# A change to a kernel

A Trainium2 kernel in raw Bass. Each change is traced through the code before it is run; then its result is given, and at the end why.

## The inputs

From the reference program:

~~~python
kernel_name = 'mk_xattn_ffn_d1_seqx_r4_72a2ea'
~~~

The reference program's inputs, by name, type and shape:

~~~text
x: float32 [32, 128, 256]
ctx_1024: float32 [32, 128, 256]
L0_xattn_igate_kernel: float32 [768, 4]
L0_xattn_igate_bias: float32 [4]
L0_xattn_fgate_kernel: float32 [768, 4]
L0_xattn_fgate_bias: float32 [4]
L0_xattn_outnorm_scale: float32 [256]
L0_ffn_router_w: float32 [8, 256]
L0_ffn_w1: float32 [8, 256, 1024]
L0_ffn_w2: float32 [8, 1024, 256]
~~~

## The kernel

This version passes the check below. Parts that the changes do not touch are left out, as marked.

~~~python
from contextlib import ExitStack
import numpy as np
import concourse.bass as bass
from concourse import mybir
ALU = mybir.AluOpType
ACT = mybir.ActivationFunctionType
AX = mybir.AxisListType
F32, F16, BF16 = mybir.dt.float32, mybir.dt.float16, mybir.dt.bfloat16
I32, U8 = mybir.dt.int32, mybir.dt.uint8
P = 128
NB, S, D = 32, 128, 256
NH, DH = 4, 64
NE, HID = 8, 1024
G = 4
NG = NB // G
NT = NB * S
CK = D // P
MK = HID // P
R = G * NH
GC = 3 * NH
ROW = D + 4
REGION = NT + P
# ... lines 23 to 25 left out
LAST = NG - 1
# ... lines 27 to 29 left out
XR, XT, HR, YO, RW = 3, 2, 3, 3, 6
SPARE = NE * REGION
WSCALE = 16.0
W1, W2 = CK * HID, MK * D
# ... lines 34 to 42 stand in the diff
C_EBASE = C_W8 + NE
C_FULL = C_EBASE + NE
# ... lines 45 to 48 left out
C_LA = C_TOK + NB
C_LB = C_LA + 1
C_MM = C_LB + 1
# ... lines 52 to 60 left out
def after(eng, sem, value):
    if value <= 0:
        return
    eng.wait_ge(sem, value)
def tile_of(step, slot):
    return PER * (step - 2) + slot - LAG
def build(nc, x, ctx_n, ctx_t, gate_w_in, gate_b_in, gamma, rw_t, w1, w2, cf, cb, pad_rows, out):
    with ExitStack() as stack:
# ... lines 69 to 74 left out
        rows = nc.dram_tensor("rows", (SPARE + P, ROW), F32, kind="Internal").ap()
        cst = sb("cst", [P, C_F32])
        cbf = sb("cbf", [P, C_BF], BF16)
        ident = cst[:, C_IDENT:C_IDENT + P]
# ... lines 79 to 112 left out
        at = sb("at", [P, G, 32])
        ms = sb("ms", [P, P])
        lA = sb("lA", [P, P])
        rM = sb("rM", [P, NH, P])
        mm_ = sb("mm", [P, G, NH])
# ... lines 118 to 176 left out
        A0, A1, A2, SB, H0, H1, YB, XB = bank
        HB = [H0, H1]
        DB = [A0, A1, A2, A2]
        KB = [A0, A1]
# ... lines 181 to 186 stand in the diff
        SF = SB[:, 0:G * GC]
        CS = SB[:, 64:64 + R]
        LG = SB[:, 96:96 + G * NE]
        RK = SB[:, 128:128 + G * NE]
        CN = SB[:, 160:160 + NE]
        s_cst = sem("constants_loaded")
        s_cbf = sem("half_constants_loaded")
# ... lines 194 to 197 left out
        s_spare = sem("spare_rows_stored")
        s_w = [sem(f"weights_loaded{i}") for i in range(2 * NE)]
        s_wh = sem("weights_high")
        s_wl = sem("weights_low")
# ... lines 202 to 205 left out
        s_bn1 = sem("x_stats")
        s_mv1 = sem("x_mean_var")
        s_ve1 = sem("x_var_eps")
        s_rs1 = sem("x_rstd")
        s_nm1 = sem("x_shift")
        s_xn = sem("x_normed")
        s_tq = sem("q_transposed")
        s_qk = sem("q_copied")
        s_gt = sem("gates_summed")
        s_gb = sem("gates_biased")
# ... lines 216 to 222 left out
        s_lt = sem("gate_decay_transposed")
        s_scan = sem("gate_cummax")
        s_lA = sem("gate_rows_left")
        s_rM = sem("gate_rows_right")
        s_mt = sem("gate_max_transposed")
        s_mm = sem("gate_max_token")
# ... lines 229 to 235 left out
        s_u = sem("pv_copied")
        s_sq = sem("pv_squared")
        s_ss = sem("pv_sumsq")
        s_n = sem("normaliser_steps")
        s_hrs = sem("head_rstd")
        s_hn = sem("head_scaled")
        s_tg = sem("head_gamma")
        s_x1 = sem("x1_ready")
        s_x1o = sem("x1_stored")
        s_bn2 = sem("x1_stats")
        s_mv2 = sem("x1_mean_var")
        s_ve2 = sem("x1_var_eps")
        s_rs2 = sem("x1_rstd")
        s_nm2 = sem("x1_shift")
        s_xn2 = sem("x1_normed")
        s_rt = sem("x1n_transposed")
        s_rTc = sem("x1n_T_copied")
        s_lg = sem("logits_ready")
        s_lgc = sem("logits_copied")
# ... lines 255 to 258 left out
        s_e21 = sem("router_exp")
# ... lines 260 to 286 left out
        NM = 4
        NL = 18
# ... lines 289 to 295 stand in the diff
        def live(i):
            return 0 <= i < TILES
# ... lines 298 to 303 left out
        def _(sp):
            def load_x(g):
                after(sp, s_tq, 2 * g)
                sp.dma_start(xin[:, :, :], x[:, G * g:G * (g + 1), :]).then_inc(s_x, 16)
            def load_x_again(g):
                after(sp, s_x1o, 16 * g)
                after(sp, s_xn2, 2 * g)
                sp.dma_start(xres[:, :, :], x[:, G * g:G * (g + 1), :]).then_inc(s_xa, 16)
            def load_k(g):
                after(sp, s_kq, 2 * (g - 1))
                sp.dma_start(kT[g % 2][:, :, :, :], ctx_t[:, G * g:G * (g + 1)]).then_inc(s_k[g % 2], 16)
            def load_c(g):
                after(sp, s_vc, g)
                sp.dma_start(ctn[:, :, :], ctx_n[:, G * g:G * (g + 1)]).then_inc(s_c, 16)
            def load_w(half):
                e = half // 2
                if half % 2 == 0:
                    sp.dma_start(first_stage(e).rearrange("p (c n) -> p c n", c=CK),
                                 w1[e].rearrange("(c p) n -> p c n", p=P)).then_inc(s_w[half], 16)
                else:
                    sp.dma_start(second_stage(e).rearrange("p (m n) -> p m n", m=MK),
                                 w2[e].rearrange("(m p) n -> p m n", p=P)).then_inc(s_w[half], 16)
            def store_x1(g):
                sp.wait_ge(s_x1, g + 1)
                sp.dma_start(out[g * G * P:(g + 1) * G * P, :].rearrange("(b p) d -> p b d", p=P),
                             xres[:, :, :]).then_inc(s_x1o, 16)
            def load_rows(i):
                if i % PER == 0 and i <= PER * (LAST - 1):
                    sp.wait_ge(s_tab, 2 * (i // PER + 1))
                    sp.wait_ge(s_sc, 16 * 2 * G * (i // PER + 2))
                if i == PER * (LAST - 1):
                    sp.wait_ge(s_pad, 16 * NE)
                    sp.wait_ge(s_spare, 16 * 2)
# ... lines 337 to 339 left out
                sp.dma_start(xrow[i % XR][:, :], rows[bass.ds(r, P), :]).then_inc(s_xr[i % XR], 16)
            def pad_rows_of(e):
                r = sp.value_load(padr[0:1, e:e + 1], min_val=e * REGION, max_val=e * REGION + NT)
                sp.dma_start(rows[bass.ds(r, P), :], pad_rows).then_inc(s_pad, 16)
            load_x(0)
            sp.dma_start(cst[:, :], cf).then_inc(s_cst, 16)
            sp.dma_start(gate_w[:, :, :], gate_w_in).then_inc(s_gw, 16)
            load_k(0)
            sp.dma_start(gate_b[:, :, :], gate_b_in).then_inc(s_cst, 16)
            sp.dma_start(cbf[:, :], cb.bitcast(BF16)).then_inc(s_cbf, 16)
# ... lines 350 to 378 stand in the diff
                    if live(i + 2):
                        if i + 2 == PER * (LAST - 1):
                            sp.wait_ge(s_pr, 1)
# ... lines 382 to 392 stand in the diff
            steps(step)
            sp.wait_ge(s_oa, 16 * TILES)
            sp.wait_ge(s_x1o, 16 * NG)
        @block.tensor
        def _(pe):
            pe.wait_ge(s_cst, N_CST)
            pe.wait_ge(s_gws, 1)
# ... lines 400 to 406 stand in the diff
                else:
                    after(pe, s_scan, g)
                    after(pe, s_lA, g)
# ... lines 410 to 421 stand in the diff
                    for j in range(2 * CK):
                        left = qT[g % 2][:, b, j, :] if j < CK else kT[g % 2][:, b, j - CK, :]
                        mm = pe.matmul(SF[:, b * GC:(b + 1) * GC], left, gate_w[:, j, :],
                                       start=(j == 0), stop=(j == 2 * CK - 1))
                mm.then_inc(s_gt, 1)
            def cumsum(g):
                pe.wait_ge(s_lf, g + 1)
                pe.wait_ge(s_gb, g + 1)
                after(pe, s_sa, g - 1)
                after(pe, s_tb, NL * (g - 3) + 1)
# ... lines 432 to 454 stand in the diff
                    pe.matmul(DB[b][:, :].rearrange("p (h n) -> p h n", h=NH), cbf[:, B_IDENT:B_IDENT + P], mask,
                              start=True, stop=False)
                for b in few:
                    r0 = 32 * b
                    pe.matmul(DB[b][:, :], lA[r0:r0 + 32, :], rM[r0:r0 + 32, :, :],
                              start=False, stop=True).then_inc(s_d, 1)
            def scores(g, h):
# ... lines 462 to 464 left out
                for b2 in range(2):
                    b = 2 * h + b2
                    for hp in range(2):
                        for par in range(2):
                            rows_ = slice(DH * par, DH * par + DH)
                            o = KB[par][:, (2 * b2 + hp) * P:(2 * b2 + hp + 1) * P]
                            mm = pe.matmul(o, kT[g % 2][rows_, b, hp, :], qT[g % 2][rows_, b, hp, :],
                                           start=True, stop=True)
                mm.then_inc(s_kq, 1)
            def values(g, b):
# ... lines 475 to 478 left out
                if b == 3:
                    pe.wait_ge(s_u, 4 * g + 1)
                    pe.wait_ge(s_sq, 4 * g + 1)
                for h4 in range(NH):
                    c0 = (2 * (b % 2) + h4 // 2) * P
                    mm = pe.matmul(VB[b][:, h4 * (DH + 1):(h4 + 1) * (DH + 1)],
                                   ct[b // 2][:, h4 % 2, c0:c0 + P], vt[:, b, h4, :], start=True, stop=True)
                mm.then_inc(s_pv, 1)
            def router_turn(g, h):
# ... lines 488 to 507 stand in the diff
                        mm = pe.matmul(LG[:, b * NE:(b + 1) * NE], rT[:, b, j, :], rwT[:, j, :],
                                       start=(j == 0), stop=(j == CK - 1))
# ... lines 510 to 516 stand in the diff
                    mm = pe.matmul(RK[:, n * NE:], ones_h, q[:, 0:G - n, :], start=False,
                                   stop=(n == G - 1), skip_group_check=True)
                mm.then_inc(s_rank, 1)
            def counts(g):
# ... lines 521 to 526 stand in the diff
                for j in range(CK):
                    mm = pe.transpose(XP[:, j * P:(j + 1) * P], xrow[i % XR][:, j * P:(j + 1) * P], ident)
                mm.then_inc(s_xtp, 1)
# ... lines 530 to 536 left out
            def weights(i, at, n):
                return wbytes[:, bass.ds(experts[i] * EXPERT + 2 * at, 2 * n)].bitcast(F16)
            def hidden(i, a):
                if a == 0:
# ... lines 541 to 546 stand in the diff
                    pe.wait_ge(s_xth, i + 1)
                    pe.wait_ge(s_xtc, i + 1)
                after(pe, s_gf, 2 * (i - 1) + a + 1)
                after(pe, s_gh, 2 * (i - 1) + a + 1)
                for m4 in range(4):
                    m = 4 * a + m4
                    o = HB[a][:, m4 * P:(m4 + 1) * P]
                    for c in range(CK):
# ... lines 555 to 558 left out
                        mm = pe.matmul(o, lo, xT[i % XT][:, c, :], start=False, stop=(c == CK - 1))
                mm.then_inc(s_h, 1)
            def output(i, a):
# ... lines 562 to 566 left out
                for m4 in range(4):
                    w = 2 * W1 + (4 * a + m4) * 2 * D
# ... lines 569 to 578 stand in the diff
                    if r > 0:
                        counts(r)
# ... lines 581 to 622 left out
        def _(act):
            act.preload_act_table_set("natural_log_exp_and_others")
            act.wait_ge(s_cst, N_CST)
            def x_norm(g, h):
                if h == 0:
                    act.wait_ge(s_nm1, g + 1)
                for b in range(2 * h, 2 * h + 2):
                    ins = act.activation(xin[:, b, :], xin[:, b, :], ACT.Identity, bias=nm1[:, b:b + 1],
                                         scale=rs1[:, b:b + 1])
                if h == 1:
                    ins.then_inc(s_xn, 1)
            def turned(g, h):
                act.wait_ge(s_tq, 2 * g + h + 1)
                if h == 0:
# ... lines 637 to 643 stand in the diff
                act.activation(ga[:, :, :], gsb[:, :, NH:2 * NH], ACT.Abs).then_inc(s_ga, 1)
                act.wait_ge(s_ga, g + 1)
                act.activation(ge[:, :, :], ga[:, :, :], ACT.Exp, scale=-1.0).then_inc(s_ge, 1)
                act.wait_ge(s_ge, g + 1)
                after(act, s_lf, g)
                act.activation(gl_[:, :, :], ge[:, :, :], ACT.Ln, bias=1.0).then_inc(s_gl, 1)
# ... lines 650 to 656 stand in the diff
                after(act, s_n, 5 * (g - 1) + 2)
                act.activation(en[:, :], mm_[:, :, :].rearrange("p b h -> p (b h)"), ACT.Exp, scale=-1.0
                               ).then_inc(s_en, 1)
            def decay(g, b):
# ... lines 661 to 668 left out
            def values(g, b):
# ... lines 670 to 673 left out
                act.activation(u[:, NH * b:NH * (b + 1), :], hd, ACT.Copy).then_inc(s_u, 1)
                if b == 0:
                    act.wait_ge(s_pv, 4 * g + 2)
                act.activation(sq[:, NH * b:NH * (b + 1), :], hd[:, :, 0:DH], ACT.Square).then_inc(s_sq, 1)
            def weights_high(half):
                e = half // 2
                act.wait_ge(s_w[half], 16)
                after(act, s_wl, half)
                if half % 2 == 0:
                    act.activation(wall[:, e, 0:W1], first_stage(e), ACT.Copy, scale=WSCALE).then_inc(s_wh, 1)
# ... lines 684 to 687 left out
            def x1_norm(g, h):
                if h == 0:
                    act.wait_ge(s_nm2, g + 1)
                    after(act, s_sc, 16 * 2 * G * g)
                for b in range(2 * h, 2 * h + 2):
                    ins = act.activation(rowb[:, b, 0:D], xres[:, b, :], ACT.Identity, bias=nm2[:, b:b + 1],
                                         scale=rs2[:, b:b + 1])
                ins.then_inc(s_xn2, 1)
            def router_turned(g, h):
                act.wait_ge(s_rt, 2 * g + h + 1)
# ... lines 698 to 704 stand in the diff
                act.activation(gf[a], HB[a][:, :], ACT.Gelu, scale=1.0 / WSCALE).then_inc(s_gf, 1)
                after(act, s_m2, 2 * i + a + 1 - HR)
                act.activation(gh[(2 * i + a) % HR][:, :, :], HB[a][:, :].rearrange("p (m n) -> p m n", m=4), ACT.Gelu,
                               scale=1.0 / WSCALE).then_inc(s_gh, 1)
            def tile_high(i):
                act.wait_ge(s_xtp, i + 1)
                after(act, s_h, 2 * (i - XT) + 2)
                act.activation(xT[i % XT][:, 0:CK, :], XP.rearrange("p (j n) -> p j n", j=CK), ACT.Copy
                               ).then_inc(s_xth, 1)
            def weigh(i):
                act.wait_ge(s_m2, 2 * i + 2)
# ... lines 716 to 721 stand in the diff
                        act.preload_act_table_set("natural_log_exp_and_others")
                    floor(w)
                    for b in range(G - 1):
                        decay(w, b)
                if m is not None:
# ... lines 727 to 733 stand in the diff
                    if live(i):
                        gelu(i, 0)
                    if j == 1 and w is not None:
                        values(w, 2)
                    if j == 3 and m is not None:
                        rows_left(m)
                    if j == 3 and f is not None:
                        x_norm(f, 0)
# ... lines 742 to 753 left out
                    if j == 1 and w is not None:
                        values(w, 3)
                    if j == 3 and f is not None:
                        x_norm(f, 1)
                    if j == 4 and w is not None:
                        x1_norm(w, 1)
                    if j == 4 and f is not None:
                        turned(f, 0)
                        turned(f, 1)
# ... lines 763 to 770 stand in the diff
            w8 = cst[:, C_W8:C_W8 + NE].unsqueeze(1).to_broadcast([P, G, NE])
            def spread(t):
                return t.unsqueeze(2).to_broadcast([P, G, NE])
            def x_stats(g):
                dve.wait_ge(s_x, 16 * (g + 1))
                for b in range(G):
                    dve.bn_stats(st1[:, b, :], xin[:, b, :]).then_inc(s_bn1, 1)
            def x_moments(g):
                after(dve, s_ve1, g)
                for b in range(G):
                    dve.wait_ge(s_bn1, G * g + b + 1)
                    dve.bn_aggr(mv1[:, b, :], st1[:, b, :]).then_inc(s_mv1, 1)
            def x_shift(g):
                dve.wait_ge(s_rs1, g + 1)
                after(dve, s_xn, g)
                dve.scalar_tensor_tensor(nm1[:, :], mv1[:, :, 0], -1.0, rs1[:, :], ALU.mult, ALU.mult
                                         ).then_inc(s_nm1, 1)
            def x1_stats(g):
                dve.wait_ge(s_x1, g + 1)
                for b in range(G):
                    dve.bn_stats(st2[:, b, :], xres[:, b, :]).then_inc(s_bn2, 1)
            def x1_moments(g):
                after(dve, s_ve2, g)
                for b in range(G):
                    dve.wait_ge(s_bn2, G * g + b + 1)
                    dve.bn_aggr(mv2[:, b, :], st2[:, b, :]).then_inc(s_mv2, 1)
            def x1_shift(g):
                dve.wait_ge(s_rs2, g + 1)
                after(dve, s_xn2, 2 * g)
                dve.scalar_tensor_tensor(nm2[:, :], mv2[:, :, 0], -1.0, rs2[:, :], ALU.mult, ALU.mult
                                         ).then_inc(s_nm2, 1)
            def head_norm(g):
                dve.wait_ge(s_hrs, g + 1)
                dve.tensor_tensor(u[:, :, 0:DH], u[:, :, 0:DH], hrs[:, :].unsqueeze(2).to_broadcast([P, R, DH]),
                                  ALU.mult).then_inc(s_hn, 1)
            def head_gamma(g):
                dve.wait_ge(s_hn, g + 1)
                hd = u[:, :, :].rearrange("p (b h) d -> p b h d", h=NH)[:, :, :, 0:DH]
                gm = gam[:, :].rearrange("p (h d) -> p h d", h=NH).unsqueeze(1).to_broadcast([P, G, NH, DH])
                dve.tensor_tensor(hd, hd, gm, ALU.mult).then_inc(s_tg, 1)
            def residual(g):
                dve.wait_ge(s_tg, g + 1)
                dve.wait_ge(s_xa, 16 * (g + 1))
                xg = xres[:, :, :].rearrange("p b (h d) -> p (b h) d", h=NH)
                dve.tensor_tensor(xg, xg, u[:, :, 0:DH], ALU.add).then_inc(s_x1, 1)
            def scores(g, h, par):
                dve.wait_ge(s_kq, 2 * g + h + 1)
                if h == 1:
                    dve.wait_ge(s_dt, 4 * g + 4)
                dve.scalar_tensor_tensor(ct[h][:, par, :], KB[par][:, :], DH ** -0.5, ct[h][:, par, :],
                                         ALU.mult, ALU.mult).then_inc(s_ct, 1)
            def weights_low(half):
                e = half // 2
                dve.wait_ge(s_wh, half + 1)
# ... lines 825 to 831 left out
            def gates_biased(g):
# ... lines 833 to 837 left out
                dve.tensor_tensor(gsb[:, :, :], SF.rearrange("p (b j) -> p b j", b=G), gate_b[:, :, :], ALU.add
                                  ).then_inc(s_gb, 1)
            def log_forget(g):
                dve.wait_ge(s_gb, g + 1)
                dve.wait_ge(s_gl, g + 1)
                after(dve, s_csp, g)
                dve.scalar_tensor_tensor(lf[:, :, :], gsb[:, :, NH:2 * NH], 0.0, gl_[:, :, :], ALU.min, ALU.subtract
                                         ).then_inc(s_lf, 1)
            def decay_in(g):
                dve.wait_ge(s_csp, g + 1)
                cs = CS.rearrange("p (b h) -> p b h", b=G)
                after(dve, s_lt, g)
                dve.tensor_tensor(at[:, :, 0:2 * NH].rearrange("p b (k h) -> p b k h", k=2),
                                  gsb[:, :, 0:NH].unsqueeze(2).to_broadcast([P, G, 2, NH]),
                                  cs.unsqueeze(2).to_broadcast([P, G, 2, NH]), ALU.subtract).then_inc(s_ax, 1)
                after(dve, s_mm, g)
                dve.tensor_copy(csb[:, :, :], cs).then_inc(s_csb, 1)
            def cummax(g):
# ... lines 856 to 862 stand in the diff
                after(dve, s_d, 4 * g)
                dve.scalar_tensor_tensor(rM[:, :, :], ms[:, :].unsqueeze(1).to_broadcast([P, NH, P]),
                                         cst[:, C_RA:C_RA + 1],
                                         cst[:, C_RB:C_RB + NH].unsqueeze(2).to_broadcast([P, NH, P]),
                                         ALU.add, ALU.mult).then_inc(s_rM, 1)
            def max_token(g):
# ... lines 869 to 875 stand in the diff
                if j == 0:
                    dve.wait_ge(s_lg, g + 1)
                    dve.tensor_copy(lg[:, :, :], LG.rearrange("p (b e) -> p b e", b=G)).then_inc(s_lgc, 1)
                elif j == 1:
                    dve.wait_ge(s_lgc, g + 1)
                    dve.reduce_max(m1[:, :], lg[:, :, :], AX.X).then_inc(s_r, 1)
                elif j == 2:
# ... lines 883 to 924 left out
            def slots_of(g):
                dve.wait_ge(s_rank, g + 1)
                after(dve, s_cnt, g)
                dve.tensor_tensor(sa[:, :, :, :].rearrange("p k b e -> p k (b e)"),
                                  oh[:, :, :, :].rearrange("p k b e -> p k (b e)"),
                                  RK.unsqueeze(1).to_broadcast([P, 2, G * NE]), ALU.mult).then_inc(s_sa, 1)
            def meta(g, j):
# ... lines 932 to 944 left out
                elif j == 3:
                    dve.wait_ge(s_me, NM * g + 3)
                    dve.tensor_tensor(rowb[:, :, D + 2], e21[:, :], c1[:, :], ALU.mult).then_inc(s_me, 1)
# ... lines 948 to 951 left out
            def head_var(g, j):
                if j == 0:
                    dve.wait_ge(s_u, G * (g + 1))
                    dve.scalar_tensor_tensor(n0[:, :], u[:, :, DH], -1.0, u[:, :, DH], ALU.mult, ALU.max
                                             ).then_inc(s_n, 1)
                elif j == 1:
                    dve.wait_ge(s_sq, G * (g + 1))
# ... lines 959 to 1041 left out
            def tile_low(i):
                dve.wait_ge(s_xth, i + 1)
                dve.tensor_tensor(xT[i % XT][:, CK:2 * CK, :], XP.rearrange("p (j n) -> p j n", j=CK),
                                  xT[i % XT][:, 0:CK, :], ALU.subtract).then_inc(s_xtc, 1)
            def row_weights(i):
# ... lines 1047 to 1049 left out
                dve.tensor_scalar(cw0[:, :], xrow[k][:, D + 3:D + 4], ekey[:, i:i + 1],
                                  xrow[k][:, D + 1:D + 2], ALU.is_equal, ALU.mult).then_inc(s_cw0, 1)
# ... lines 1052 to 1055 left out
                dve.tensor_tensor(cw[o][:, :], cw0[:, :], xrow[k][:, D + 2:D + 3], ALU.add).then_inc(s_cw, 1)
            dve.memset(at[:, :, :], 0.0)
            dve.memset(dn[:, :], 0.0)
            x_stats(0)
            dve.wait_ge(s_gw, 16)
            dve.tensor_tensor(gate_w[:, CK:2 * CK, :], gate_w[:, CK:2 * CK, :], gate_w[:, 2 * CK:3 * CK, :], ALU.add
                              ).then_inc(s_gws, 1)
            x_moments(0)
            x_shift(0)
            dve.wait_ge(s_cst, N_CST)
# ... lines 1066 to 1071 stand in the diff
                    slots_of(r)
                    if listed:
                        list_step(r, 0)
                    for n in range(1, 5):
                        meta(r, n)
                for j in slots(t):
                    i = tile_of(t, j)
                    if j == 0 and w is not None:
                        scores(w, 0, 0)
                        scores(w, 0, 1)
                    if live(i):
                        low(i, 0)
                    if j == 0 and m is not None:
                        log_forget(m)
                    if j == 0 and w is not None:
                        scores(w, 1, 0)
                        scores(w, 1, 1)
# ... lines 1089 to 1099 stand in the diff
                    if j == 7 and w is not None:
                        for n in range(5, 9):
                            router(w, n)
                    if live(i + 1):
                        tile_low(i + 1)
# ... lines 1105 to 1111 stand in the diff
                    if j == 4 and m is not None:
                        max_token(m)
                    if live(i):
# ... lines 1115 to 1127 stand in the diff
                        head_gamma(w)
                    if j == 3 and m is not None:
                        rows_right(m)
                    if j == 3 and w is not None:
                        x1_moments(w)
                    if j == 6 and w is not None:
                        for n in range(5):
                            router(w, n)
                    if j == 7 and w is not None:
                        for n in range(9, 14):
                            router(w, n)
                    if j == 7 and f is not None:
# ... lines 1140 to 1147 stand in the diff
            pool.memset(vt[:, :, :, DH:DH + 1], 1.0).then_inc(s_prepg, 1)
            pool.memset(mhalf[:, :], -0.5).then_inc(s_prepg, 1)
            pool.memset(euler[:, :], float(np.e)).then_inc(s_prepg, 1)
            pool.wait_ge(s_prepg, 3)
            def x_rstd(g):
                pool.wait_ge(s_mv1, G * (g + 1))
                pool.tensor_scalar(ve1[:, :], mv1[:, :, 1], EPS, None, ALU.add).then_inc(s_ve1, 1)
                pool.wait_ge(s_ve1, g + 1)
                after(pool, s_xn, g)
                after(pool, s_nm1, g)
                pool.tensor_tensor(rs1[:, :], ve1[:, :], mhalf[:, 0:G], ALU.pow).then_inc(s_rs1, 1)
            def x1_rstd(g):
                pool.wait_ge(s_mv2, G * (g + 1))
                pool.tensor_scalar(ve2[:, :], mv2[:, :, 1], EPS, None, ALU.add).then_inc(s_ve2, 1)
                pool.wait_ge(s_ve2, g + 1)
                after(pool, s_xn2, 2 * g)
                pool.tensor_tensor(rs2[:, :], ve2[:, :], mhalf[:, 0:G], ALU.pow).then_inc(s_rs2, 1)
            def centre(g):
                pool.wait_ge(s_gb, g + 1)
                pool.wait_ge(s_c, 16 * (g + 1))
                after(pool, s_pv, 4 * g)
                pool.tensor_tensor(vt[:, :, :, 0:DH], ctn[:, :, :].rearrange("p b (h d) -> p b h d", h=NH),
                                   gsb[:, :, 2 * NH:GC].unsqueeze(3).to_broadcast([P, G, NH, DH]),
                                   ALU.subtract).then_inc(s_vc, 1)
            def head_rstd(g):
                pool.wait_ge(s_n, 5 * g + 5)
                after(pool, s_hn, g)
                pool.tensor_tensor(hrs[:, :], hv[:, :], mhalf[:, :], ALU.pow).then_inc(s_hrs, 1)
            def router_exp(g):
                pool.wait_ge(s_d21, g + 1)
                after(pool, s_meta, g)
                pool.tensor_tensor(e21[:, :], euler[:, :], d21[:, :], ALU.pow).then_inc(s_e21, 1)
            def scatter(g, b):
# ... lines 1181 to 1188 left out
            def add(i):
                if i % PER == 0:
                    pool.wait_ge(s_x1o, 16 * min(i // PER + 2, NG))
                pool.wait_ge(s_yo, i + 1)
                pool.wait_ge(s_cw, i + 1)
                after(pool, s_oa, 16 * i)
# ... lines 1195 to 1218 stand in the diff
            pool.wait_ge(s_oa, 16 * TILES)
def constants():
# ... lines 1221 to 1252 left out
def laid_out(inputs):
    a = {n: np.asarray(v, np.float32) for n, v in inputs.items()}
    x, ctx = a["x"], a["ctx_1024"]
    gates = np.concatenate([a["L0_xattn_igate_kernel"], a["L0_xattn_fgate_kernel"]], 1)
# ... lines 1257 to 1290 left out
~~~

## The check

Each version is built for the chip and then run in the instruction-level simulator with its race detector on. The run must end, and the outputs must be finite and agree with the reference within bounds. A version can fail by a data race, a semaphore race, a deadlock, NaN or inf, wrong values, a read of memory that it has not written, or a refusal by the build. The simulator fills memory that was never written with NaN and refuses most reads of bytes that still belong to an earlier tile. The race detector takes semaphore waits and drains, with what follows from them, as order. Queue order serves between TensorE's matmuls and transposes, except in the row-tile case below; on another engine it does not order a compute instruction's write after an earlier compute instruction's read, whatever the distance. It also counts as data races, when nothing orders them, two engines on one PSUM bank and 32-partition quadrant, reads included; two matmuls from different row tiles of one tiling mode into one bank and quadrant; and two Pool instructions in which different Q7 cores both read or both write the same 16 partitions, the cores being counted from each operand's start partition. A wait on an engine's compute instruction covers its earlier compute instructions. Most reads of SBUF or PSUM bytes last written under another tensor's name are refused, padding included.

## Change 1, to the kernel above

~~~diff
--- before.py
+++ after.py
@@ -34,9 +34,7 @@
 EXPERT = 2 * 2 * (W1 + W2)
 EPS = 1e-5
 NEG = -1e30
-SPLIT = {(-2, 7): (0,), (-1, 1): (1,), (-1, 2): (2,), (-1, 4): (3,), (-1, 6): (4,),
-         (0, 0): (5,), (0, 2): (6,), (0, 4): (7,), (0, 5): (8,), (0, 6): (9,), (0, 7): (10,),
-         (1, 0): (11,), (1, 2): (12,), (1, 4): (13,), (1, 6): (14,), (1, 7): (15,)}
+STEADY = 2
 C_IDENT = 0
 C_TRI = C_IDENT + P
 C_W8 = C_TRI + P
@@ -181,6 +179,14 @@
         VB = [A2, A0, A1, A2]
         QB = [A2, A0]
         TB = [A1, A2]
+        def turn_bank(g, h):
+            return HB[h] if g < STEADY + 2 else QB[h]
+        def decay_bank(g):
+            return YB if g < STEADY + 1 else A0
+        def max_bank(g):
+            return YB[:, 2 * P:3 * P] if g < STEADY + 1 else A1[:, 0:P]
+        def router_bank(g, h):
+            return [XB, YB][h] if g < STEADY else TB[h]
         XP = XB[:, 0:CK * P]
         Y = YB[:, 0:D]
         YX = YB[:, D:2 * D]
@@ -289,7 +295,7 @@
         def group(g):
             return g if 0 <= g < NG else None
         def steps(step):
-            for t in range(-2, NG + 1):
+            for t in range(STEADY, NG + 1):
                 step(t, group(t), group(t + 1), group(t + 2), group(t - 1))
         def slots(t):
             return range(SLOTS if t < NG else LAG + TILES - PER * (LAST - 1) + 2)
@@ -350,29 +356,31 @@
             sp.dma_start(gam[:, :], gamma.rearrange("(o d) -> o d", o=1).to_broadcast([P, D])).then_inc(s_cst, 16)
             sp.dma_start(rwT[:, :, :], rw_t).then_inc(s_cst, 16)
             load_c(0)
-            for half in range(3):
+            load_x_again(0)
+            for half in range(4):
                 load_w(half)
+            load_x(1)
+            load_k(1)
+            for half in range(4, 9):
+                load_w(half)
+            load_c(1)
+            load_x(2)
+            load_k(2)
+            for half in range(9, 13):
+                load_w(half)
+            sp.dma_start(rows[SPARE:SPARE + P, :], pad_rows).then_inc(s_spare, 16)
+            sp.dma_start(out[NT:NT + P, :], pad_rows[:, 0:D]).then_inc(s_spare, 16)
+            store_x1(0)
+            for half in range(13, 2 * NE):
+                load_w(half)
+            load_x(3)
+            load_x_again(1)
+            load_c(2)
+            load_k(3)
+            store_x1(1)
+            load_c(3)
             def step(t, w, m, f, r):
-                if t == -2:
-                    load_x(1)
-                    load_x_again(0)
-                    load_k(1)
-                    for half in range(3, 7):
-                        load_w(half)
-                if t == -1:
-                    load_x(2)
-                    load_c(1)
-                    for half in range(7, 12):
-                        load_w(half)
-                    sp.dma_start(rows[SPARE:SPARE + P, :], pad_rows).then_inc(s_spare, 16)
-                    sp.dma_start(out[NT:NT + P, :], pad_rows[:, 0:D]).then_inc(s_spare, 16)
-                if t == 0:
-                    load_k(2)
-                    for half in range(12, 2 * NE):
-                        load_w(half)
-                if t == 1:
-                    load_x_again(1)
-                if t > 0 and f is not None:
+                if f is not None:
                     load_x(f)
                 for j in slots(t):
                     i = tile_of(t, j)
@@ -382,11 +390,11 @@
                             for e in range(NE):
                                 pad_rows_of(e)
                         load_rows(i + 2)
-                    if j == 0 and t > 0 and f is not None:
+                    if j == 0 and f is not None:
                         load_k(f)
-                    if j == 1 and t > 1 and w is not None:
+                    if j == 1 and w is not None:
                         load_x_again(w)
-                    if j == 3 and t >= 0 and f is not None:
+                    if j == 3 and f is not None:
                         load_c(m + 1)
                     if j == 4 and w is not None:
                         store_x1(w)
@@ -400,7 +408,9 @@
             def turn(g, h):
                 if h == 0:
                     pe.wait_ge(s_xn, g + 1)
-                if h == 0:
+                if g < STEADY + 2:
+                    after(pe, s_qk, 2 * (g - 1) + h + 1)
+                elif h == 0:
                     after(pe, s_u, 4 * (g - 1))
                     after(pe, s_sq, 4 * (g - 1))
                     after(pe, s_qk, 2 * g - 1)
@@ -410,12 +420,12 @@
                     after(pe, s_qk, 2 * g)
                 for b2 in range(2):
                     for j in range(CK):
-                        mm = pe.transpose(QB[h][:, (2 * b2 + j) * P:(2 * b2 + j + 1) * P],
+                        mm = pe.transpose(turn_bank(g, h)[:, (2 * b2 + j) * P:(2 * b2 + j + 1) * P],
                                           xin[:, 2 * h + b2, j * P:(j + 1) * P], ident)
                 mm.then_inc(s_tq, 1)
             def gates(g):
                 pe.wait_ge(s_k[g % 2], 16 * (g // 2 + 1))
-                after(pe, s_lgc, g - 1)
+                after(pe, s_lgc, min(g - 1, 1) if g < STEADY + 2 else g - 1)
                 after(pe, s_csb, g)
                 for b in range(G):
                     pe.wait_ge(s_qk, 2 * g + b // 2 + 1)
@@ -432,23 +442,34 @@
                 pe.matmul(CS, tri, lf[:, :, :], start=True, stop=True).then_inc(s_csp, 1)
             def decay_turn(g):
                 pe.wait_ge(s_ax, g + 1)
-                after(pe, s_u, 4 * (g - 1) + 2)
-                after(pe, s_sq, 4 * (g - 1) + 2)
-                after(pe, s_qk, 2 * (g + 1))
-                pe.transpose(A0[:, 0:P], at[:, :, :].rearrange("p b j -> p (b j)"), ident).then_inc(s_lt, 1)
+                if g < STEADY + 1:
+                    after(pe, s_mm, g)
+                    after(pe, s_rTc, 2 * (g - 1))
+                else:
+                    after(pe, s_u, 4 * (g - 1) + 2)
+                    after(pe, s_sq, 4 * (g - 1) + 2)
+                    after(pe, s_qk, 2 * (g + 1))
+                pe.transpose(decay_bank(g)[:, 0:P], at[:, :, :].rearrange("p b j -> p (b j)"), ident).then_inc(s_lt, 1)
             def max_turn(g):
                 pe.wait_ge(s_scan, g + 1)
-                after(pe, s_u, 4 * (g - 1) + 3)
-                after(pe, s_sq, 4 * (g - 1) + 3)
-                pe.transpose(A1[:, 0:P], ms[:, :], ident).then_inc(s_mt, 1)
+                if g < STEADY + 1:
+                    pe.wait_ge(s_lA, g + 1)
+                else:
+                    after(pe, s_u, 4 * (g - 1) + 3)
+                    after(pe, s_sq, 4 * (g - 1) + 3)
+                pe.transpose(max_bank(g), ms[:, :], ident).then_inc(s_mt, 1)
             mask = cbf[:, B_MASK:B_MASK + P].unsqueeze(1).to_broadcast([P, NH, P])
             def logd(g, few):
                 if few[0] == 0:
                     pe.wait_ge(s_lA, g + 1)
                     pe.wait_ge(s_rM, g + 1)
                     pe.wait_ge(s_mm, g + 1)
-                    after(pe, s_rTc, 2 * g)
-                    pe.wait_ge(s_qk, 2 * min(g + 2, NG))
+                    if g < STEADY:
+                        after(pe, s_u, 4 * g)
+                        after(pe, s_sq, 4 * g)
+                    else:
+                        after(pe, s_rTc, 2 * g)
+                        pe.wait_ge(s_qk, 2 * min(g + 2, NG))
                 else:
                     pe.wait_ge(s_dt, 4 * g + 3)
                 for b in few:
@@ -488,20 +509,23 @@
                 pe.wait_ge(s_xn2, 2 * g + h + 1)
                 pe.wait_ge(s_u, 4 * g + 4)
                 pe.wait_ge(s_sq, 4 * g + 4)
-                if h == 0:
+                if g < STEADY:
+                    after(pe, s_rTc, 2 * (g - 1) + h + 1)
+                    pe.wait_ge(s_mm, g + 2)
+                elif h == 0:
                     pe.wait_ge(s_mm, min(g + 2, NG))
                 else:
                     pe.wait_ge(s_qk, 2 * min(g + 3, NG) - 1)
                 for b2 in range(2):
                     for j in range(CK):
-                        mm = pe.transpose(TB[h][:, (2 * b2 + j) * P:(2 * b2 + j + 1) * P],
+                        mm = pe.transpose(router_bank(g, h)[:, (2 * b2 + j) * P:(2 * b2 + j + 1) * P],
                                           rowb[:, 2 * h + b2, j * P:(j + 1) * P], ident)
                 mm.then_inc(s_rt, 1)
             def logits(g):
                 after(pe, s_tb, NL * (g - 2) + 1)
                 after(pe, s_sa, g)
                 pe.wait_ge(s_csb, min(g + 2, NG))
-                pe.wait_ge(s_gb, min(g + 2, NG))
+                pe.wait_ge(s_gb, 4 if g == 1 else min(g + 2, NG))
                 for b in range(G):
                     pe.wait_ge(s_rTc, 2 * g + b // 2 + 1)
                     for j in range(CK):
@@ -510,7 +534,7 @@
                 mm.then_inc(s_lg, 1)
             def ranks(g):
                 pe.wait_ge(s_msk, g + 1)
-                pe.wait_ge(s_gb, min(g + 3, NG))
+                pe.wait_ge(s_gb, 2 if g == 0 else min(g + 3, NG))
                 q = msk[g % 2]
                 pe.matmul(RK, tri_h, q[:, 1:G + 1, :], start=True, stop=False, skip_group_check=True)
                 for n in range(G):
@@ -521,6 +545,8 @@
                 pe.wait_ge(s_cum, g + 1)
                 pe.matmul(CN, ones_h, msk[(g + 1) % 2][:, 0, :], start=True, stop=True).then_inc(s_cnt, 1)
             def tile_turn(i):
+                if i == 0:
+                    pe.wait_ge(s_rTc, 2 * STEADY)
                 pe.wait_ge(s_xr[i % XR], 16 * (i // XR + 1))
                 after(pe, s_xth, i)
                 after(pe, s_xtc, i)
@@ -541,6 +567,7 @@
                     if i == 0:
                         pe.wait_ge(s_wl, 2 * NE)
                         pe.wait_ge(s_wh, 2 * NE)
+                        pe.wait_ge(s_qk, 2 * (STEADY + 2))
                     if i % PER == 0:
                         pe.wait_ge(s_tab, 2 * (min(i // PER, LAST - 1) + 1))
                     experts[i] = pe.snap(expert(i), min_val=0, max_val=NE - 1)
@@ -569,10 +596,40 @@
                     pe.matmul(YB[:, :], gh[q][:, m4, :], weights(i, w, 2 * D), start=(a == 0 and m4 == 0), stop=False)
                     mm = pe.matmul(Y, gl[q][:, m4, :], weights(i, w, D), start=False, stop=(a == 1 and m4 == 3))
                 mm.then_inc(s_m2, 1)
+            def middle(g):
+                cumsum(g)
+                decay_turn(g)
+                max_turn(g)
+            def window(w):
+                logd(w, (0, 1, 2))
+                if w > 0:
+                    ranks(w - 1)
+                scores(w, 0)
+                logd(w, (3,))
+                scores(w, 1)
+                if w == 0:
+                    turn(1, 0)
+                    turn(1, 1)
+                for b in range(G):
+                    values(w, b)
+                gates(w + 1)
+                middle(w + 1)
+                turn(w + 2, 0)
+                turn(w + 2, 1)
+                if w == 1:
+                    gates(3)
+                router_turn(w, 0)
+                router_turn(w, 1)
+                logits(w)
+            turn(0, 0)
+            turn(0, 1)
+            gates(0)
+            middle(0)
+            pe.wait_ge(s_cbf, 16)
+            window(0)
+            window(1)
             def step(t, w, m, f, r):
                 if w is not None:
-                    if t == 0:
-                        pe.wait_ge(s_cbf, 16)
                     logd(w, (0, 1, 2))
                 if r is not None:
                     ranks(r)
@@ -637,7 +694,7 @@
                     after(act, s_kq, 2 * (g - 1))
                     after(act, s_tb, NL * (g - 3))
                 act.activation(qT[g % 2][:, 2 * h:2 * h + 2, :, :],
-                               QB[h][:, :].rearrange("p (b j n) -> p b j n", b=2, j=CK), ACT.Copy
+                               turn_bank(g, h)[:, :].rearrange("p (b j n) -> p b j n", b=2, j=CK), ACT.Copy
                                ).then_inc(s_qk, 1)
             def log_sigmoid(g):
                 act.wait_ge(s_gb, g + 1)
@@ -650,7 +707,7 @@
             def rows_left(g):
                 act.wait_ge(s_scan, g + 1)
                 after(act, s_d, 4 * g)
-                act.activation(lA[:, :], A0[:, 0:P], ACT.Identity, bias=cst[:, C_LB:C_LB + 1],
+                act.activation(lA[:, :], decay_bank(g)[:, 0:P], ACT.Identity, bias=cst[:, C_LB:C_LB + 1],
                                scale=cst[:, C_LA:C_LA + 1]).then_inc(s_lA, 1)
             def floor(g):
                 act.wait_ge(s_mm, g + 1)
@@ -698,7 +755,8 @@
                 if h == 0:
                     act.wait_ge(s_pv, 4 * g + 4)
                 act.activation(rT[:, 2 * h:2 * h + 2, :, :],
-                               TB[h][:, :].rearrange("p (b j n) -> p b j n", b=2, j=CK), ACT.Copy).then_inc(s_rTc, 1)
+                               router_bank(g, h)[:, :].rearrange("p (b j n) -> p b j n", b=2, j=CK), ACT.Copy
+                               ).then_inc(s_rTc, 1)
             def gelu(i, a):
                 act.wait_ge(s_h, 2 * i + a + 1)
                 after(act, s_glo, 2 * (i - 1) + a + 1)
@@ -716,6 +774,47 @@
                 act.wait_ge(s_cw, i + 1)
                 after(act, s_yo, i)
                 act.activation(yx[:, :], YX, ACT.Copy, scale=cw[i % RW][:, :]).then_inc(s_yx, 1)
+            def window(w):
+                first = 2 + 5 * w
+                floor(w)
+                for b in range(G - 1):
+                    decay(w, b)
+                if w == 0:
+                    x_norm(1, 0)
+                    x_norm(1, 1)
+                decay(w, G - 1)
+                weights_high(first)
+                if w == 0:
+                    turned(1, 0)
+                    turned(1, 1)
+                weights_high(first + 1)
+                values(w, 0)
+                values(w, 1)
+                weights_high(first + 2)
+                values(w, 2)
+                values(w, 3)
+                log_sigmoid(w + 1)
+                x_norm(w + 2, 0)
+                x_norm(w + 2, 1)
+                rows_left(w + 1)
+                x1_norm(w, 0)
+                x1_norm(w, 1)
+                turned(w + 2, 0)
+                turned(w + 2, 1)
+                weights_high(first + 3)
+                router_turned(w, 0)
+                router_turned(w, 1)
+                weights_high(first + 4)
+            x_norm(0, 0)
+            x_norm(0, 1)
+            turned(0, 0)
+            turned(0, 1)
+            weights_high(0)
+            log_sigmoid(0)
+            rows_left(0)
+            weights_high(1)
+            window(0)
+            window(1)
             def step(t, w, m, f, r):
                 if w is not None:
                     if t > 2:
@@ -727,7 +826,7 @@
                     log_sigmoid(m)
                 if w is not None:
                     decay(w, G - 1)
-                if w is not None and t > 1:
+                if w is not None:
                     act.preload_act_table_set("gelu_and_others")
                 for j in slots(t):
                     i = tile_of(t, j)
@@ -763,8 +862,8 @@
                     if j == 5 and w is not None:
                         router_turned(w, 0)
                         router_turned(w, 1)
-                    for half in SPLIT.get((t, j), ()):
-                        weights_high(half)
+                    if t == STEADY and j < 4:
+                        weights_high(12 + j)
             steps(step)
         @block.vector
         def _(dve):
@@ -856,7 +955,7 @@
                 dve.wait_ge(s_lt, g + 1)
                 after(dve, s_mt, g)
                 after(dve, s_rM, g)
-                dve.tensor_tensor_scan(ms[:, :], A0[:, 0:P], cst[:, C_MM:C_MM + 1].to_broadcast([P, P]), -3e38,
+                dve.tensor_tensor_scan(ms[:, :], decay_bank(g)[:, 0:P], cst[:, C_MM:C_MM + 1].to_broadcast([P, P]), -3e38,
                                        ALU.max, ALU.mult).then_inc(s_scan, 1)
             def rows_right(g):
                 dve.wait_ge(s_scan, g + 1)
@@ -869,7 +968,7 @@
                 dve.wait_ge(s_mt, g + 1)
                 dve.wait_ge(s_csb, g + 1)
                 after(dve, s_en, g)
-                dve.tensor_tensor(mm_[:, :, :], A1[:, 0:P].rearrange("p (b j) -> p b j", b=G)[:, :, NH:2 * NH],
+                dve.tensor_tensor(mm_[:, :, :], max_bank(g).rearrange("p (b j) -> p b j", b=G)[:, :, NH:2 * NH],
                                   csb[:, :, :], ALU.add).then_inc(s_mm, 1)
             def router(g, j):
                 r = NR * g
@@ -1066,6 +1165,58 @@
             dve.wait_ge(s_cbf, 16)
             dve.tensor_copy(msk[0][:, 0, :], base_h).then_inc(s_gws, 1)
             dve.wait_ge(s_gws, 2)
+            def middle(g):
+                cummax(g)
+                rows_right(g)
+                max_token(g)
+            def window(w):
+                first = 2 + 5 * w
+                if w == 0:
+                    x_stats(1)
+                    x_moments(1)
+                else:
+                    slots_of(w - 1)
+                    for n in range(1, 5):
+                        meta(w - 1, n)
+                scores(w, 0, 0)
+                scores(w, 0, 1)
+                if w == 0:
+                    x_shift(1)
+                scores(w, 1, 0)
+                scores(w, 1, 1)
+                weights_low(first)
+                x_stats(w + 2)
+                x_moments(w + 2)
+                weights_low(first + 1)
+                for n in range(6):
+                    head_var(w, n)
+                weights_low(first + 2)
+                head_norm(w)
+                head_gamma(w)
+                x_shift(w + 2)
+                residual(w)
+                x1_stats(w)
+                x1_moments(w)
+                gates_biased(w + 1)
+                x1_shift(w)
+                log_forget(w + 1)
+                decay_in(w + 1)
+                middle(w + 1)
+                if w == 1:
+                    gates_biased(3)
+                weights_low(first + 3)
+                for n in range(14):
+                    router(w, n)
+                meta(w, 0)
+                weights_low(first + 4)
+            weights_low(0)
+            gates_biased(0)
+            log_forget(0)
+            decay_in(0)
+            middle(0)
+            weights_low(1)
+            window(0)
+            window(1)
             def step(t, w, m, f, r):
                 listed = r is not None and r > 0
                 if r is not None:
@@ -1089,11 +1240,9 @@
                     if j == 1 and listed:
                         for n in range(1, 8):
                             list_step(r, n)
-                    if j == 3 and m is not None:
-                        cummax(m)
                     if j == 3 and w is not None:
                         residual(w)
-                    if j == 3 and f is not None and t > -2:
+                    if j == 3 and f is not None:
                         x_shift(f)
                     if j == 4 and w is not None:
                         x1_shift(w)
@@ -1105,7 +1254,7 @@
                         row_weights(i + 1)
                     if j == 1 and m is not None:
                         decay_in(m)
-                    if j == 2 and f is not None and t > -2:
+                    if j == 2 and f is not None:
                         x_stats(f)
                     if j == 3 and w is not None:
                         x1_stats(w)
@@ -1115,13 +1264,15 @@
                         low(i, 1)
                     if live(i - 1):
                         weigh(i - 1)
+                    if j == 1 and w is not None:
+                        for n in range(6):
+                            head_var(w, n)
                     if j == 1 and listed:
                         for n in range(8, 16):
                             list_step(r, n)
-                    if j == 1 and w is not None:
-                        for n in range(6):
-                            head_var(w, n)
-                    if j == 2 and f is not None and t > -2:
+                    if j == 2 and m is not None:
+                        cummax(m)
+                    if j == 2 and f is not None:
                         x_moments(f)
                     if j == 2 and w is not None:
                         head_norm(w)
@@ -1140,8 +1291,8 @@
                         gates_biased(f)
                     if j == 7 and w is not None:
                         meta(w, 0)
-                    for half in SPLIT.get((t, j), ()):
-                        weights_low(half)
+                    if t == STEADY and j < 4:
+                        weights_low(12 + j)
             steps(step)
         @block.gpsimd
         def _(pool):
@@ -1195,24 +1346,40 @@
                 pool.indirect_dma_start(
                     out=out[:, :], out_offset=bass.IndirectOffsetOnAxis(ap=dst[i % RW][:, 0:1], axis=0),
                     in_=yo[i % YO][:, :], in_offset=None, compute_op=ALU.add).then_inc(s_oa, 16)
+            def window(w):
+                if w == 0:
+                    x_rstd(1)
+                else:
+                    for b in range(G):
+                        scatter(w - 1, b)
+                head_rstd(w)
+                x_rstd(w + 2)
+                x1_rstd(w)
+                centre(w + 1)
+                router_exp(w)
             x_rstd(0)
+            centre(0)
+            window(0)
+            window(1)
             def step(t, w, m, f, r):
                 for j in slots(t):
                     i = tile_of(t, j)
+                    if j in (0, 1, 3) and r is not None:
+                        scatter(r, j)
                     if j == 1 and m is not None:
                         centre(m)
                     if j == 2 and w is not None:
                         head_rstd(w)
-                    if j == 3 and f is not None and t > -2:
+                    if j == 3 and f is not None:
                         x_rstd(f)
                     if j == 3 and w is not None:
                         x1_rstd(w)
+                    if j == 2 and r is not None:
+                        scatter(r, j)
                     if live(i - 2):
                         if i - 2 == PER * (LAST - 1):
                             pool.wait_ge(s_spare, 16 * 2)
                         add(i - 2)
-                    if j < G and r is not None:
-                        scatter(r, j)
                     if j == 7 and w is not None:
                         router_exp(w)
             steps(step)
~~~

### Trace

1. The diff in order.
- `SPLIT` goes and `STEADY = 2` arrives.
- Bank pickers are added: `turn_bank` (H0/H1 for g<4), `decay_bank` (YB for g<3), `max_bank` (YB 256:384 for g<3), `router_bank` (XB/YB for g<2).
- `steps` starts at t=2.
- SP gets a straight-line prologue of loads.
- PE waits change in `turn`, `gates`, `decay_turn`, `max_turn`, `logd`, `router_turn`, `logits`, `ranks`, `tile_turn` and `hidden`.
- `window(0)` and `window(1)` are added on PE, ACT, DVE and Pool.
- Weight halves 12..15 move to step 2, slots 0..3.
- `cummax` moves from slot 3 to late in slot 2, and `head_var` moves before `list_step` 8..15.
- Pool scatters move within their slots.

2. Is every group stage issued once? PE turns 0 before the windows, 1 and 2 in window 0, and 3 in window 1. Gates: 0, 1, then 2 and 3. `middle`: 0, 1, 2. Step 2 has w=2, m=3, f=4, r=1, so it continues with `logd(2)`, the middle of 3, turn 4 and ranks 1. DVE biases 0,1,2,3, and weight halves are 0,1, then 2..6, 7..11 and 12..15. SP issues x 0..3, k 0..3, c 0..3 and x-again 0,1. All counts meet.

3. YB serves four users. `decay_turn(0)` writes it; DVE `cummax` reads after `s_lt`; ACT `rows_left` reads the same bank after `s_scan >= g+1`, so the two readers do not overlap. `max_turn(0)` has `pe.wait_ge(s_lA, g + 1)`, so PE writes after ACT has read. `max_token` reads after `s_mt`. `decay_turn(1)` waits for `s_mm` 1. `router_turn(0,1)` waits for `s_mm >= 2`; `decay_turn(2)` waits for `s_mm` 2 and `s_rTc` 2; `router_turn(1,1)` waits for `s_rTc` 2 and `s_mm` 3. `tile_turn(0)` waits for `s_rTc` 4 and precedes the first output on PE. Every handover of YB has its wait.

4. XB and H0/H1. `router_turn(1,0)` waits for `s_rTc` 1, and `tile_turn(0)` for 4. `turn(1,h)` waits for `s_qk` 1 and 2, `turn(3,h)` for 5 and 6. `hidden(0)` waits for `s_qk >= 8`, the end of `turned(3,1)`. Closed.

5. A0/A1/A2 without turns in them. `logd(1)` waits for `s_u` and `s_sq` 4, the last ACT reads of values(0). `logd(2)` waits for `s_rTc` 4; ACT issues `router_turned(1,1)` after `values(1,3)`, so completion covers those reads. `decay_turn(3)` goes to A0 with `s_u`, `s_sq` 10 and `s_qk` 8. `turn(4,0)` goes to A2 with `s_u` 12. Good.

6. SB is shared by SF, CS, LG, RK and CN. Could `gates(3)` write while DVE reads SB? It waits for `s_csb` 3, which DVE issues after `slots_of(0)` and `gates_biased(2)`. DVE next waits for `s_gt`. `logits(1)` then waits for `s_gb` 4, the read of SF by `gates_biased(3)`. `ranks(0)` waits for `s_gb` 2 and `s_msk` 1, the latter after `lg` was copied. `gates(2)` against `slots_of(0)`: values(1) come first on PE and consume `ct`, which DVE writes after `slots_of(0)`; the waits inside PE `values` are among the lines left out. `cumsum(2)` has `s_sa` 1.

7. Deadlock, before the windows. ACT `weights_high(0)` follows `turned(0)`. DVE `weights_low(0)` waits for `s_wh` 1, then `gates_biased(0)`. DVE `weights_low(1)` comes after `middle(0)`; ACT `weights_high(1)` comes after `rows_left(0)`, which needs the scan already issued. No cycle.

8. Deadlock, window 0. ACT stops at `x_norm(1,0)` for `s_nm1` 2; DVE gives it after `scores(0,0,*)`, which need only `s_kq` 1 from PE, before `logd(0,(3,))`. Then decay 3, `s_dt` 4, `scores(0,1,*)`. DVE `x_stats(2)` needs `load_x(2)`, whose `s_tq` 4 comes from turn 1 before `values`; the `load_c(1)` ahead on SP needs `s_vc` 1 from `centre(0)`. ACT halves 3 and 4 need `s_wl` 3 and 4, both before `head_var(0)`. DVE `head_var(0)` needs `s_u` 4, which ACT gives after half 4. Pool `head_rstd(0)`, then `x_rstd(2)`, then `x1_rstd(0)` match DVE `head_var`, `x_shift(2)`, `x1_moments`. ACT half 5 needs low(4), and half 6 needs low(5); both precede the router on DVE.

9. Window 1. Pool scatters group 0 after ranks 0, `slots_of(0)` and the meta steps, none needing later Pool work. SP: `load_x(3)` wants `s_tq` 6 from window 0; `load_x_again(1)` wants `s_x1o` 16 and `s_xn2` 2; `load_c(2)` wants `s_vc` 2; `load_k(3)` wants `s_kq` 4. `gates(3)` wants `s_qk` 8, and ACT does `turned(3)` before `router_turned(1)`. `centre(2)` needs c at 48 and `s_pv` 8, both available before `gates_biased(3)`. No cycle.

10. Same-engine overwrites on DVE. `x_stats(2)` rewrites `st1`: `s_x` 48 follows `s_tq` 4, which follows `s_xn` 2 and so `s_nm1` 2. `x1_stats(1)` rewrites `st2` after `s_x1` 2, an own later increment. `gates_biased(3)` rewrites `gsb` after `s_gt` 4; PE had waited for `s_ax` 3 and `s_csb` 3. `ms` is guarded by `s_mt` and `s_rM`, `lA` and `rM` by `s_d` 4g. The Trainium skill says a queue alone does not make even read-after-write safe on this engine; these are all semaphore chains.

11. Step 2 weights. `hidden(0)` waits for `s_wl` and `s_wh` 16, produced through slot 3 on both engines. If tile 0 fell in slot 3 or earlier, ACT `gelu(0,0)` would stand before its half. `LAG` is left out, so the printed lines do not decide it. The staging areas' addresses are left out too.

12. `cummax(m)` late in slot 2 needs `decay_turn(m)`, which needs `decay_in` (slot 1), `s_u` 4w+2 and `s_qk` 2(m+1). DVE has already issued `low(i,1)`, `tile_low(i+1)` and `weigh(i-1)`, which is what PE could want early in slot 3. The PE slot is not printed; no printed edge forms a cycle. `head_var` before `list_step` 8..15 needs ACT values(w,3), which needs no list result.

13. ACT tables: the windows use Exp, Ln, Abs, Copy, Identity and Square under the preloaded log/exp set; step 2 loads the gelu set only after its decays. DVE and ACT operands are fp32 PSUM reads, legal; Pool touches SBUF only.

14. Nothing found fails on the printed lines. The riskiest new access is the shared YB: ACT's `rows_left` against PE's `max_turn`, closed by `pe.wait_ge(s_lA, g + 1)`. The remaining doubt is a hang from an unseen slot number. The forecast is that it passes.

Verdict before the run: it passes the check (chance of passing: 77 in 100).

### Result

The version passed the check. It also gave the right result on a Trainium2 chip.

## Why change 1 passed

A near version deadlocked:

~~~text
DeadlockException: Deadlock detected!
simulate(): machine quiescent with 9 timeline(s) still parked — deadlock:
  Core 0: DVE waits for ACT, ACT waits for DVE.
  Core 0: DVE is stuck at I-16302 (EventSemaphore, just before kernel.py:941): gate_log (Sem142) is 1 and must be >= 2. ACT I-14515 (Activation, kernel.py:706) would add 1, but comes 4 instructions after I-14508, where ACT is stuck; 6 more instructions would add to it.
  Core 0: ACT is stuck at I-14508 (Activation, kernel.py:742): weights_low (Sem124) is 4 and must be >= 5. DVE I-16310 (TensorScalarPtr, kernel.py:923) would add 1, but comes 5 instructions after I-16302, where DVE is stuck; 11 more instructions would add to it.
[cut]
~~~

From that version to this one (the hunks that bear on the fault; 4 others are left out):

~~~diff
--- before.py
+++ after.py
@@ -789,8 +789,9 @@
                     turned(1, 1)
                 weights_high(first + 1)
-                for b in range(G):
-                    values(w, b)
+                values(w, 0)
+                values(w, 1)
                 weights_high(first + 2)
-                weights_high(first + 3)
+                values(w, 2)
+                values(w, 3)
                 log_sigmoid(w + 1)
                 x_norm(w + 2, 0)
@@ -801,9 +802,8 @@
                 turned(w + 2, 0)
                 turned(w + 2, 1)
+                weights_high(first + 3)
                 router_turned(w, 0)
                 router_turned(w, 1)
                 weights_high(first + 4)
-                weights_high(first + 5)
-                weights_high(first + 6)
             x_norm(0, 0)
             x_norm(0, 1)
@@ -1184,9 +1186,10 @@
                 scores(w, 1, 1)
                 weights_low(first)
+                x_stats(w + 2)
+                x_moments(w + 2)
                 weights_low(first + 1)
                 for n in range(6):
                     head_var(w, n)
-                x_stats(w + 2)
-                x_moments(w + 2)
+                weights_low(first + 2)
                 head_norm(w)
                 head_gamma(w)
@@ -1199,16 +1202,12 @@
                 log_forget(w + 1)
                 decay_in(w + 1)
-                weights_low(first + 2)
                 middle(w + 1)
                 if w == 1:
                     gates_biased(3)
                 weights_low(first + 3)
-                for n in range(9):
-                    router(w, n)
-                for n in range(9, 14):
+                for n in range(14):
                     router(w, n)
                 meta(w, 0)
-                for n in range(4, 7):
-                    weights_low(first + n)
+                weights_low(first + 4)
             weights_low(0)
             gates_biased(0)
~~~

The easiest place to break is the interleaving of weight halves with gate work on ACT and DVE. Both queues run in issue order, and `weights_high(half)` does `after(act, s_wl, half)`.

In the near version, ACT in window 0 issued `weights_high(first + 3)`, half 5, before `log_sigmoid(w + 1)`. Half 5 needs `s_wl` at 5, which `weights_low(4)` gives. DVE issued that low half only after `log_forget(w + 1)`, which needs `s_gl` at 2 from `log_sigmoid(1)`. The message shows both ends: weights_low is 4 and must be 5, gate_log is 1 and must be 2.

This version opens the cycle from both sides. ACT issues half 5 after `log_sigmoid` and `turned(w + 2, 1)`. DVE issues `weights_low(first + 2)`, low 4, before `head_norm(w)`. ACT half 4, between `values(w, 1)` and `values(w, 2)`, needs only low 3, which DVE issues before `head_var`. DVE can then receive `s_u` 4.

The bank moves hold through waits in the code. In YB, `max_turn` has `pe.wait_ge(s_lA, g + 1)`, so PE does not write while ACT reads. `decay_turn` waits for `s_mm` and `s_rTc`, and `router_turn(1, 1)` for `s_mm` 3 and `s_rTc` 2. The deciding rule, in-order waits forming a cycle, comes from the code and the message.

The trace in hindsight. The forecast was right. Step 8 decided it: it matched ACT halves 3 to 6 against the DVE lows, the relation the near version broke. Steps 3 to 5 close the bank moves.

Step 6 is false in "DVE next waits for `s_gt`": after `decay_in(2)` raises `s_csb` to 3, DVE goes to `middle(2)`, whose `cummax` waits for `s_lt` 3. It is still safe there, since `cummax` reads YB rather than SB.

Step 6 also rested on left-out lines for the `s_gt` wait and for `values`; steps 11 and 12 rested on the unprinted `LAG` and PE slot. The simulator pass settles those doubts for the checker, and the separate chip run gave right results.

To carry over. When paired conversions between two in-order engines are interleaved with other work, write both issue orders side by side and check, for each half, that what its wait needs is not queued behind something the waiting engine has yet to issue.
